# A change to a kernel

A Trainium2 kernel in raw Bass. Each change is traced through the code before it is run; then its result is given, and at the end why.

## The inputs

From the reference program:

~~~python
kernel_name = 'mk_seq_postln_d1_jaxref_r8_44db34'
~~~

The reference program's inputs, by name, type and shape:

~~~text
L0_attn_hidden_states: float32 [2, 1024, 512]
L0_attn_up_w: float32 [128, 512]
L0_attn_gate_w: float32 [128, 512]
L0_attn_local_point: float32 [128]
L0_attn_local_approx_output: float32 [512, 128]
L0_attn_fuse_weight: float32 [512, 128, 6]
L0_attn_discount_factor: float32 [6]
L0_attn_ffn_gate_w: float32 [1248, 512]
L0_attn_ffn_up_w: float32 [1248, 512]
L0_attn_ffn_down_w: float32 [512, 1248]
L0_ffn_c1_w: float32 [16, 512]
L0_ffn_c2_w: float32 [1792, 16]
L0_ffn_w1: float32 [1792, 512]
L0_ffn_w2t: float32 [1792, 512]
~~~

## The kernel

This version passes the check below. Parts that the changes do not touch are left out, as marked.

~~~python
from contextlib import ExitStack, contextmanager
import concourse.bass as bass
from concourse import mybir
F32 = mybir.dt.float32
F16 = mybir.dt.float16
BF16 = mybir.dt.bfloat16
I32 = mybir.dt.int32
U8 = mybir.dt.uint8
ALU = mybir.AluOpType
ACT = mybir.ActivationFunctionType
AX = mybir.AxisListType
P = 128
TOKENS, H, S, G = 2048, 512, 128, 6
F1, F2, RANK, SPARSITY = 1248, 1792, 16, 32
THD, EPS = 2.5, 1e-5
KC = H // P
GT = 512
GROUPS = TOKENS // GT
TPG = GT // P
C1 = -(-F1 // P)
C2 = F2 // P
U1, U2 = C1 // 2, C2 // 2
BLOCKS = F2 // SPARSITY
COPIES = P // RANK
PICK_COLS = 448
PICKS = F2 // PICK_COLS
PB = PICK_COLS // SPARSITY
BPC = P // SPARSITY
W2_SLOT, W1_SLOT = 2 * H, 3 * H
W2_SHIFT = 2 * W2_SLOT
W2_AT = 0
AUX_AT = W2_AT + C2 * W2_SLOT
AUX_WORDS = 2048
W1_AT = AUX_AT + AUX_WORDS
BIG_WORDS = W1_AT + C1 * W1_SLOT
TERMS = G + 1
RING = 3
XT_AT = W2_AT
FUSE_AT = XT_AT + 2 * KC * GT
UG_AT = FUSE_AT + (TERMS + 1) * H
TERM_AT = UG_AT + KC * 2 * S
UNUSED_AT = TERM_AT + TERMS * GT
assert UNUSED_AT + TPG * H <= W1_AT - W1_SLOT
# ... lines 44 to 53 stand in the diff
    def did(self, instruction):
        instruction.then_inc(self.sem, 1)
        self.n += 1
    def settle(self):
        self.engine.wait_ge(self.sem, self.base + self.n)
    @contextmanager
    def loop(self, start, end, per):
# ... lines 61 to 66 left out
def program(nc, x, x_t, ug_t, point, discount, fuse_t, w1_all, c1_rep, c2_rep, w2_all, consts, out):
    ctx = ExitStack()
    with ctx:
        def sb(name, shape, dt):
            return ctx.enter_context(nc.sbuf_tensor(name, shape, dt))
        def sem(name):
            return ctx.enter_context(nc.semaphore(name))
        big = sb("big", [P, 2 * BIG_WORDS], F16)
        big16, big32 = big[:, :], big[:, :].bitcast(F32)
        rows = sb("rows", [P, GROUPS * TPG, H], F32)
        xs = sb("xs", [P, GROUPS * 2 * KC * GT], F16)
        work = sb("work", [P, 2 * 3072], F16)
        work32 = work[:, :].bitcast(F32)
        c2_stack = sb("c2_stack", [P, F2], BF16)
        c1_parts = sb("c1_parts", [P, 2 * KC * P], F16)
# ... lines 82 to 95 stand in the diff
        x_exp, x_scale, x_inv = sc[:, 16:20], sc[:, 20:24], sc[:, 24:28]
        w_max, w_exp, w_scale, w_inv = sc[:, 28:30], sc[:, 30:32], sc[:, 32:34], sc[:, 34:36]
        gate_out, up_out, down_out = sc[:, 36:40], sc[:, 40:44], sc[:, 44:48]
        w1_part_max = sc[:, 36:42]
        spare, hid_out = sc[:, 48:52], sc[:, 52:53]
        factor = sc[:, 53:53 + G]
        c1_part, c1_spare, c1_exp, c1_scale, c1_inv = [sc[:, i:i + 1] for i in range(59, 64)]
# ... lines 103 to 110 left out
        def words(at, n):
            return big32[:, at:at + n]
# ... lines 113 to 115 left out
        def fuse_part(m, part):
            at = 2 * (FUSE_AT + m * H) + part * H
            return big16[:, at:at + H]
        def term_part(m, part, a=0, n=GT):
            at = 2 * (TERM_AT + m * GT) + part * GT + a
# ... lines 121 to 125 left out
        def w1_part(s, k, part):
            at = 2 * W1_AT + k * 2 * H + part * H
            return lambda a, n: big16[:, bass.ds(s * (2 * W1_SLOT) + (at + a), n)]
        def w2_part(c, k, part):
            at = 2 * W2_AT + k * 2 * H + part * H
            return lambda a, n: big16[:, bass.ds(c * (2 * W2_SLOT) + (at + a), n)]
        def x_part16(g, part, kc, a=0, n=GT):
            return xs[:, bass.ds(g * (2 * KC * GT) + ((part * KC + kc) * GT + a), n)]
        act32 = [work32[:, j * GT:(j + 1) * GT] for j in range(2)]
        def act_part(pair, j, part, a=0, n=GT):
            return work[:, bass.ds((pair % 2) * (4 * GT) + (4 * GT + (2 * j + part) * GT + a), n)]
# ... lines 137 to 140 left out
        c2_round = spare_x(GROUPS - 1, 2 * KC * P, F2).bitcast(BF16)
        a32 = AUX_AT
        x1_part = [big16[:, 2 * a32 + i * H:2 * a32 + (i + 1) * H] for i in range(2)]
        a16 = 2 * (a32 + H)
        z_rest = words(a32 + H, P)
        z_hi = big16[:, a16 + 256:a16 + 384].bitcast(BF16)
        z_mid = big16[:, a16 + 384:a16 + 512].bitcast(BF16)
        z_stack = big16[:, a16 + 512:a16 + 640].bitcast(BF16)
# ... lines 149 to 158 stand in the diff
        acc = [bank(f"acc{t}") for t in range(TPG)]
        pick_bank = [pick_a, pick_b]
        fuse_in = [sem(f"fuse_in{i}") for i in range(3)]
        vectors_in, const_in, small_in, c2_in = [sem(n) for n in ("vectors_in", "const_in", "small_in", "c2_in")]
        ug_in = [sem(f"ug_in{kc}") for kc in range(KC)]
        xt_in = [[sem(f"xt_in{g}_{kc}") for kc in range(KC)] for g in range(GROUPS)]
        rows_in = [sem(f"rows_in{g}") for g in range(GROUPS)]
# ... lines 166 to 171 stand in the diff
        x1t_ready, z_ready, score_ready = sem("x1t_ready"), sem("z_ready"), sem("score_ready")
        hid_ready, sparse_ready = sem("hid_ready"), sem("sparse_ready")
        factor_ready, fuse_hi, u_copied, xhi_ready = sem("factor_ready"), sem("fuse_hi"), sem("u_copied"), sem("xhi_ready")
        term_hi, c2_cast = sem("term_hi"), sem("c2_cast")
        point_negated = sem("point_negated")
        sum_copied = sem("sum_copied")
        silu_ready, act_hi = sem("silu_ready"), sem("act_hi")
        w1_hi, w2_hi = sem("w1_hi"), sem("w2_hi")
        x1_hi, x1t_copied, c1_hi = sem("x1_hi"), sem("x1t_copied"), sem("c1_hi")
        act_lo, peak_ready, term_lo = sem("act_lo"), sem("peak_ready"), sem("term_lo")
        fuse_lo = sem("fuse_lo")
        vstep = sem("vstep")
        delta_ready, terms_ready, banks_added = sem("delta_ready"), sem("terms_ready"), sem("banks_added")
        term_scaled, fuse_scaled, c2_rest = sem("term_scaled"), sem("fuse_scaled"), sem("c2_rest")
        max_part, x_scaled, w_scaled, xlo_ready = sem("max_part"), sem("x_scaled"), sem("w_scaled"), sem("xlo_ready")
        w1_lo, w2_lo, swiglu_ready = sem("w1_lo"), sem("w2_lo"), sem("swiglu_ready")
# ... lines 188 to 194 stand in the diff
        W2_PIECES = ((2, 5), (5, 8), (8, 12), (0, 2), (12, C2))
        W2_PLAN = (0, 1, 3, 4, 9, 10, 12, 13, C2)
        N1 = GROUPS * C1
        def added(phase, g, t):
            return TPG * (1 + GROUPS * phase) + TPG * g + (t + 1)
        act_passed, vector_passed, tensor_passed = sem("act_passed"), sem("vector_passed"), sem("tensor_passed")
        FUSE_LOADS = ((0, 3), (3, 6), (6, TERMS))
# ... lines 202 to 205 left out
        def apart(engine, passed):
            engine.sem_inc(passed, 1)
        block = ctx.enter_context(nc.Block())
        @block.sync
        def _(sp):
            for kc in range(KC):
                sp.dma_start(ug[:, kc * 2 * S:(kc + 1) * 2 * S], ug_t[:, kc * 2 * S:(kc + 1) * 2 * S]).then_inc(ug_in[kc], 16)
                sp.dma_start(xt[0][:, kc * GT:(kc + 1) * GT], x_t[:, kc, 0:GT]).then_inc(xt_in[0][kc], 16)
            def load_xt(g):
                for kc in range(KC):
                    sp.dma_start(xt[g % 2][:, kc * GT:(kc + 1) * GT], x_t[:, kc, g * GT:(g + 1) * GT]).then_inc(xt_in[g][kc], 16)
            for dst, src in ((point_sb[:, :], point), (disc_sb[:, :], discount)):
                sp.dma_start(dst, src).then_inc(vectors_in, 16)
            for i, (m0, m1) in enumerate(FUSE_LOADS):
                sp.dma_start(words(FUSE_AT + (m0 + 1) * H, (m1 - m0) * H), fuse_t[:, m0 * H:m1 * H]).then_inc(fuse_in[i], 16)
            sp.dma_start(const_sb[:, :], consts).then_inc(const_in, 16)
            load_xt(1)
            sp.dma_start(c1_raw, c1_rep).then_inc(small_in, 16)
            sp.dma_start(c2_raw, c2_rep).then_inc(c2_in, 16)
            half = C1 // 2 * W1_SLOT
            def load_w1(i):
                sp.dma_start(w1_raw[:, i * half:(i + 1) * half], w1_all[:, i * half:(i + 1) * half]).then_inc(w1_in[i], 16)
            load_w1(0)
            for g in (2, 3):
                sp.wait_ge(delta_pre_ready, g - 1)
                sp.wait_ge(xlo_ready, g - 1)
                load_xt(g)
            load_w1(1)
            sp.wait_ge(taylor_ready, GROUPS * TPG)
            for i, (c0, c1) in enumerate(W2_PIECES):
                if c0 == 0:
                    sp.wait_ge(xlo_ready, GROUPS)
# ... lines 238 to 247 stand in the diff
                sp.dma_start(out[tile * P:(tile + 1) * P, :], rows[:, tile, :]).then_inc(out_done, 16)
# ... lines 249 to 260 stand in the diff
                    if free is not None:
                        pe.wait_ge(banks_added, free(t))
                    if t == 0 or free is not None:
                        apart(pe, tensor_passed)
                    for ap, wp in ((0, 0), (0, 1), (1, 0)):
                        mm = nc.tensor.matmul(acc[t][:, :], act_part(pair, j, ap, t * P, P), weights(wp)(0, H),
                                              start=(first and ap == wp), stop=(last and ap == 1))
                    if done is not None:
                        mm.then_inc(done, 1)
            ug_v = ug.rearrange("p (k s) -> p k s", k=KC)
            def peaks(i, parts, dst):
# ... lines 272 to 274 left out
                for c, part in enumerate(parts):
                    mm = nc.tensor.matmul(dst[:, c * P:(c + 1) * P], part.broadcast_to([P, P]), ident32, start=True, stop=True)
                mm.then_inc(peak_ready, 1)
# ... lines 278 to 289 left out
            def up_and_delta(g):
# ... lines 291 to 293 left out
                for i, (dst, col, done) in enumerate(products if g != 2 else products[::-1]):
# ... lines 295 to 300 left out
                    for kc in range(KC):
                        if g == 0 and col == 0:
                            pe.wait_ge(ug_in[kc], 16)
                        if i == 0:
                            pe.wait_ge(xt_in[g][kc], 16)
                        mm = nc.tensor.matmul(dst[:, :], ug_v[:, kc, col:col + S], xt[g % 2][:, kc * GT:(kc + 1) * GT],
                                              start=(kc == 0), stop=(kc == KC - 1))
                    mm.then_inc(done, 1)
# ... lines 309 to 311 left out
            def taylor(g):
                for m in range(TERMS):
# ... lines 314 to 316 left out
                    for t in range(TPG):
                        if m == 0 and g:
                            pe.wait_ge(sum_copied, (g - 1) * TPG + t + 1)
                        for tp, fp in ((0, 0), (0, 1), (1, 0)):
                            mm = nc.tensor.matmul(acc[t][:, :], term_part(m, tp, t * P, P), fuse_part(m, fp),
                                                  start=(m == 0 and tp == fp), stop=(m == G and tp == 1))
                        if m == G:
                            mm.then_inc(taylor_ready, 1)
                    if m < G:
                        mm.then_inc(term_used, 1)
# ... lines 327 to 332 left out
            def transposes(tile, dst, free):
                pe.wait_ge(x1_lo, tile + 1)
                pe.wait_ge(score_used, free)
                for part in range(2):
                    for kc in range(KC):
                        mm = nc.tensor.transpose(dst[:, :].bitcast(F16)[:, part * H + kc * P:part * H + (kc + 1) * P],
                                                 x1_part[part][:, kc * P:(kc + 1) * P], ident16[:, :])
# ... lines 340 to 345 stand in the diff
                        mm = nc.tensor.matmul(dst[:, 0:P], c1_parts[:, (wp * KC + kc) * P:(wp * KC + kc + 1) * P],
# ... lines 347 to 354 stand in the diff
                for j in range(2):
                    n = g * C1 + u * 2 + j
                    s = (C1 - 1 - j) - u * 2
                    if not (start and j == 0):
                        pe.wait_ge(silu_ready, n)
                    if converted:
                        pe.wait_ge(w1_lo, 3 * n + 1)
                    split_product(pa, lambda part: w1_part(s, 0, part), g).then_inc(gate_ready, 1)
                    if after_gate is not None and j == 0:
                        after_gate()
                    if tile is not None:
                        if j == 1:
                            pe.wait_ge(score_used, tile * PICKS + (PICKS + 1))
# ... lines 368 to 372 left out
                    split_product(pb, lambda part: w1_part(s, 1, part), g).then_inc(up_ready, 1)
                    if tile is not None:
                        if j == 1:
                            pe.wait_ge(score_used, tile * PICKS + (PICKS + 2))
                        scores(tile, 2 * j + 1, pick_b)
            def down(g, u, kind, tile=None):
                before = g * U1 + u - 1
                for j in range(2):
                    m = before * 2 + j
                    slot = (C1 - 1 - j) - (u - 1) * 2 if kind != "last" else 1 - j
                    pe.wait_ge(act_lo, m + 1)
                    first, last = kind == "first" and j == 0, kind == "last" and j == 1
# ... lines 385 to 412 left out
            pe.wait_ge(c2_stacked, 1)
# ... lines 414 to 421 left out
            def second2(g, u, kind, after_first):
                before = g * U2 + u - 1
                for j in range(2):
                    c = (u - 1) * 2 + j if kind != "last" else C2 - 2 + j
                    pe.wait_ge(act_lo, N1 + before * 2 + j + 1)
                    first, last = kind == "first" and j == 0, kind == "last" and j == 1
                    second_product(before + GROUPS * U1, j, lambda part: w2_part(c, 1, part), first, last,
                                   done=sparse_ready if last else None,
# ... lines 430 to 450 stand in the diff
                    for j in range(2):
                        pe.wait_ge(act_lo, before * 2 + j + 1)
                        second_product(before, j, lambda part: w1_part(1 - j, 2, part), False, j == 1,
                                       done=down_ready if j else None)
                        if j == 0:
                            after_third()
                    return
                second2(g, u, kind, after_third)
            pe.wait_ge(w2_lo, 2 * C2 + 4)
            pe.wait_ge(silu_ready, N1)
            pe.wait_ge(swiglu_ready, N1)
            def none():
                pass
            def s(tile, k):
                def go():
                    if k >= 2:
                        pe.wait_ge(score_used, tile * PICKS + (PICKS + k - 1))
# ... lines 468 to 476 left out
            with pe.Fori(0, 2) as g:
                for i in range(2):
                    tile = g * 2 + ((GROUPS - 1) * TPG + i)
                    if i == 0:
                        unit2(g, 1, none, none, none, "first")
                        unit2(g, 2, lambda: transposes(tile, pick_a, tile * PICKS + 3), z2(tile), s(tile, 0), "middle")
                    else:
                        unit2(g, 5, z2(tile), none, s(tile, 0), "middle")
                    unit2(g, 3 * i + 3, s(tile, 1), none, s(tile, 2), "middle")
                    if i == 0:
                        unit2(g, 4, s(tile, 3), none, none, "middle")
# ... lines 488 to 495 stand in the diff
                    unit2(3, 0, none, none, none, "last")
            before = GROUPS * U2 - 1
            pe.wait_ge(act_lo, N1 + before * 2 + 2)
            for t in range(TPG):
                for j in range(2):
                    for ap, wp in ((0, 0), (0, 1), (1, 0)):
                        mm = nc.tensor.matmul(acc[t][:, :], act_part(before + GROUPS * U1, j, ap, t * P, P),
                                              w2_part(C2 - 2 + j, 1, wp)(0, H), start=False, stop=(j == 1 and ap == 1))
                mm.then_inc(sparse_ready, 1)
        @block.scalar
        def _(act):
            act.wait_ge(vectors_in, 16 * 2)
            act.activation(factor, disc_sb[:, :], ACT.Exp, scale=-1.0).then_inc(factor_ready, 1)
            def fuse_high(m):
                if m:
                    act.wait_ge(fuse_lo, m)
                act.activation(fuse_part(m, 0), fuse_raw[m], ACT.Copy, scale=fuse_scale[:, m:m + 1]).then_inc(fuse_hi, 1)
            def x_hi(g, i):
                act.wait_ge(x_scaled, g + 1)
                act.activation(xs[:, bass.ds(g * (2 * KC * GT), KC * GT)], xt[i], ACT.Copy,
                               scale=x_scale[:, bass.ds(g, 1)]).then_inc(xhi_ready, 1)
# ... lines 517 to 524 left out
            def copy_sums(g):
                for t in range(TPG):
                    act.wait_ge(taylor_ready, g * TPG + t + 1)
                    act.activation(rows[:, g * TPG + t, :], acc[t][:, :], ACT.Copy, scale=t_inv[:, g:g + 1]).then_inc(sum_copied, 1)
            def terms_high(g):
# ... lines 530 to 533 left out
                act.activation(term[g * TERMS % RING], u_bank(g)[:, :], ACT.Copy, scale=t_in[:, g:g + 1]).then_inc(u_copied, 1)
                for m in range(TERMS):
# ... lines 536 to 556 left out
                    if g == 3 and m == 4:
                        act.wait_ge(c2_stacked, 1)
# ... lines 559 to 561 left out
            def w1_high(d0, d1):
                for d in range(d0, d1):
                    s = C1 - 1 - d
                    for k in range(3):
                        if d:
                            act.wait_ge(w1_lo, 3 * (d - 1) + k + 1)
                        act.activation(w1_part(s, k, 0)(0, H), w1_raw[:, s * W1_SLOT + k * H:s * W1_SLOT + (k + 1) * H],
                                       ACT.Copy, scale=w_scale[:, 0:1]).then_inc(w1_hi, 1)
# ... lines 570 to 588 left out
            def swiglu(g, u, start=False, tile=None, slots=None):
                pair = g * U1 + u
                for j in range(2):
                    n = g * C1 + u * 2 + j
                    act.wait_ge(gate_ready, n + 1)
                    if not start:
                        act.wait_ge(act_lo, n - 1)
                    apart(act, act_passed)
                    act.activation(act32[j], pa[:, :], ACT.Silu, scale=gate_out[:, bass.ds(g, 1)]).then_inc(silu_ready, 1)
# ... lines 598 to 601 left out
                    act.activation(act_part(pair, j, 0), act32[j], ACT.Copy).then_inc(act_hi, 1)
# ... lines 603 to 609 left out
            def x1_high(tile):
                act.wait_ge(x1_ready, tile + 1)
                apart(act, act_passed)
                act.activation(x1_part[0], rows[:, bass.ds(tile, 1), :].rearrange("p a m -> p (a m)"), ACT.Copy,
                               scale=X1_SCALE).then_inc(x1_hi, 1)
            def x1t_copy(g, t, src):
                act.wait_ge(x1t_ready, g * TPG + (t + 1))
                apart(act, act_passed)
                dst = xs[:, bass.ds(g * (2 * KC * GT), 2 * KC * GT)].rearrange("p (k t) -> p k t", k=2 * KC)
                act.activation(dst[:, :, bass.ds(t * P, P)], src[:, :].bitcast(F16).rearrange("p (k t) -> p k t", k=2 * KC),
                               ACT.Copy).then_inc(x1t_copied, 1)
            def w2_high(c0, c1):
                act.wait_ge(w_scaled, 2)
                with act.Fori(c0, c1) as c:
                    for k in range(2):
                        act.wait_ge(w2_lo, c * 2 + (k + 1))
                        apart(act, act_passed)
                        act.activation(w2_part(c, k, 0)(0, H), big32[:, bass.ds(c * W2_SLOT + (W2_AT + W2_SHIFT + k * H), H)],
                                       ACT.Copy, scale=w_scale[:, 1:2]).then_inc(w2_hi, 1)
# ... lines 629 to 645 left out
            act.wait_ge(w2_lo, 2 * C2 + 4)
            with act.Fori(1, GROUPS - 1) as g:
                with act.Fori(1, U1) as u:
                    swiglu(g, u, tile=g * TPG + u - (TPG + 1))
                swiglu(g + 1, 0)
            with act.Fori(1, U1) as u:
                swiglu(GROUPS - 1, u, tile=u + (GROUPS - 1) * TPG - (TPG + 1))
# ... lines 653 to 664 stand in the diff
                    x1_high(high + (GROUPS - 1) * TPG)
            with act.Fori(0, 2) as g:
# ... lines 667 to 674 stand in the diff
            with act.Fori(2, GROUPS) as g:
                with act.Fori(0, U2) as u:
                    hidden(g, u)
        @block.gpsimd
        def _(pool):
            def low(pair, j, n):
                pool.wait_ge(act_hi, n + 1)
                nc.gpsimd.tensor_tensor(act_part(pair, j, 1), act32[j], act_part(pair, j, 0), ALU.subtract).then_inc(act_lo, 1)
# ... lines 683 to 703 left out
        def _(dve):
            v = nc.vector
            steps = Steps(dve, vstep)
            step, settle = steps.did, steps.settle
            dve.sem_inc(banks_added, TPG * (1 + GROUPS))
            dve.sem_inc(score_used, PICKS)
            dve.sem_inc(w2_lo, 4)
            def power_scales(m, e, s, inv, signal):
# ... lines 712 to 717 left out
                v.tensor_scalar(s, e, -1.0, float((254 + TOP) << 23), ALU.mult, ALU.add).then_inc(signal, 1)
            def take_tile(tile, t, scalar):
                r = rows[:, bass.ds(tile, 1), :].rearrange("p a m -> p (a m)")
                v.scalar_tensor_tensor(out=r, in0=acc[t][:, :], scalar=scalar, in1=r,
                                       op0=ALU.mult, op1=ALU.add).then_inc(banks_added, 1)
# ... lines 723 to 730 left out
            def rest_c2():
                dve.wait_ge(c2_cast, 1)
                v.scalar_tensor_tensor(out=c2_raw, in0=c2_round, scalar=c2_later, in1=c2_raw,
                                       op0=ALU.mult, op1=ALU.add).then_inc(c2_rest, 1)
            def stack_c2():
                dve.wait_ge(c2_cast, 2)
                v.scalar_tensor_tensor(out=c2_stack[:, :], in0=c2_round, scalar=c2_last, in1=c2_raw,
                                       op0=ALU.mult, op1=ALU.add).then_inc(c2_stacked, 1)
            def w1_max(i):
                dve.wait_ge(w1_in[i // 3], 16)
                at = (i // 3 * 5 + i % 3 * 2) * W1_SLOT
# ... lines 742 to 903 left out
            v.tensor_reduce(w_part[:, 0:1], w1_part_max, axis=AX.X, op=ALU.max).then_inc(max_part, 1)
# ... lines 905 to 907 left out
            def swiglu(g, u, j):
                n = g * C1 + u * 2 + j
                dve.wait_ge(up_ready, n + 1)
                dve.wait_ge(silu_ready, n + 1)
                v.scalar_tensor_tensor(out=act32[j], in0=pb[:, :], scalar=up_out[:, bass.ds(g, 1)], in1=act32[j],
                                       op0=ALU.mult, op1=ALU.mult).then_inc(swiglu_ready, 1)
# ... lines 914 to 919 left out
            def moments(g, phase, tiles=range(TPG)):
                for t in tiles:
                    dve.wait_ge(banks_added, added(phase, g, t))
                    apart(dve, vector_passed)
                    step(v.bn_stats(stats[:, t, :], row(g, t)))
                settle()
                apart(dve, vector_passed)
                for t in tiles:
                    step(v.bn_aggr(mv[:, t, :], stats[:, t, :]))
            def normalise(g, signal, tiles=range(TPG)):
                at = slice(tiles[0], tiles[-1] + 1)
                ve_, y_, ya_ = ve[:, at], y[:, at], ya[:, at]
                settle()
                step(v.tensor_scalar(ve_, mv[:, at, 1], EPS, None, ALU.add))
                settle()
                step(v.tensor_scalar(ya_.bitcast(I32), ve_.bitcast(I32), 1, None, ALU.logical_shift_right))
                settle()
                step(v.tensor_scalar(y_.bitcast(I32), ya_.bitcast(I32), -1.0, float(0x5F3759DF), ALU.mult, ALU.add))
                settle()
                for _ in range(NEWTON):
                    step(v.scalar_tensor_tensor(out=ya_, in0=y_, scalar=-0.5, in1=y_, op0=ALU.mult, op1=ALU.mult))
                    settle()
                    step(v.tensor_tensor(ya_, ya_, ve_, ALU.mult))
                    settle()
                    step(v.scalar_tensor_tensor(out=y_, in0=ya_, scalar=1.5, in1=y_, op0=ALU.add, op1=ALU.mult))
                    settle()
                for t in tiles:
                    v.tensor_scalar(row(g, t), row(g, t), mv[:, t, 0:1], y[:, t:t + 1],
                                    ALU.subtract, ALU.mult).then_inc(signal, 1)
            NEWTON = 3
            NORM_STEPS = 2 * TPG + 3 + 3 * NEWTON
            def x1_low(tile):
                dve.wait_ge(x1_hi, tile + 1)
                v.scalar_tensor_tensor(out=x1_part[1], in0=rows[:, bass.ds(tile, 1), :].rearrange("p a m -> p (a m)"),
                                       scalar=X1_SCALE, in1=x1_part[0], op0=ALU.mult, op1=ALU.subtract).then_inc(x1_lo, 1)
            def stack_z(tile, src):
                dve.wait_ge(z_ready, tile + 1)
                z = src[:, 0:P]
                step(v.tensor_copy(z_hi, z))
                settle()
                step(v.scalar_tensor_tensor(out=z_rest, in0=z_hi, scalar=z_later, in1=z, op0=ALU.mult, op1=ALU.add))
                settle()
                step(v.tensor_copy(z_mid, z_rest))
# ... lines 963 to 968 stand in the diff
                b = k % 2
                s = src[:, 0:PICK_COLS].rearrange("p (b j) -> p b j", j=SPARSITY)
                h = hit[b].rearrange("p (b j) -> p b j", j=SPARSITY)
                r = rank[b].rearrange("p (b j) -> p b j", j=SPARSITY)
                dve.wait_ge(score_ready, q + 1)
                step(v.tensor_reduce(block_max[b], s, axis=AX.X, op=ALU.max))
                settle()
                v.tensor_tensor(h, s, block_max[b].unsqueeze(2).broadcast_to([P, PB, SPARSITY]), ALU.is_equal).then_inc(score_used, 1)
# ... lines 977 to 984 stand in the diff
                    for k in range(2):
                        dve.wait_ge(w2_hi, c * 2 + (k + 1))
                        v.scalar_tensor_tensor(out=w2_part(c, k, 1)(0, H), in0=big32[:, bass.ds(c * W2_SLOT + (W2_AT + W2_SHIFT + k * H), H)],
                                               scalar=w_scale[:, 1:2], in1=w2_part(c, k, 0)(0, H),
                                               op0=ALU.mult, op1=ALU.subtract).then_inc(w2_lo, 1)
            def w2_max(i):
# ... lines 991 to 994 left out
            def w2_peak():
                settle()
                v.tensor_reduce(w_part[:, 2:3], w2_part_max, axis=AX.X, op=ALU.max).then_inc(max_part, 1)
# ... lines 998 to 1004 left out
            for u in range(U1):
                for j in range(2):
# ... lines 1007 to 1026 left out
                        w2_max(3)
                        w2_max(4)
                        w2_peak()
                    if u == U1 - 1:
                        w2_low(W2_PLAN[2 * j + 1], W2_PLAN[2 * j + 2])
            for j in range(2):
                w2_low(W2_PLAN[4 + 2 * j], W2_PLAN[5 + 2 * j])
# ... lines 1034 to 1042 stand in the diff
                if nxt is not None:
                    x1_low(nxt)
# ... lines 1045 to 1051 stand in the diff
                normalise(g - 1, x1_ready)
                swiglu(g, 1, 1)
                x1_low(g * TPG - TPG)
                with steps.loop(2, U1, TILE_STEPS) as u:
                    unit1(g, u, (g - 1) * TPG + (u - 2), (g - 1) * TPG + (u - 1))
            dve.wait_ge(w2_lo, 2 * C2 + 4)
            for g in range(GROUPS):
                dve.wait_ge(rows_in[g], 16)
            take(0, down_ready, down_out[:, 0:1])
            with steps.loop(1, GROUPS - 1, NORM_STEPS + TPG * TILE_STEPS) as g:
                group1(g)
# ... lines 1063 to 1120 stand in the diff
                moments(3, 2, [t])
            normalise(3, rows_out)
INPUTS = ["x", "x_t", "ug_t", "point", "discount", "fuse_t", "w1_all", "c1_rep", "c2_rep", "w2_all", "consts"]
def constants():
    import numpy as np
    c = np.zeros((P, CONST_COLS), np.float32)
    for p in range(P):
        piece = p // RANK
# ... lines 1129 to 1136 stand in the diff
           L0_ffn_c1_w, L0_ffn_c2_w, L0_ffn_w1, L0_ffn_w2t):
    import numpy as np
    import concourse.bacc as bacc
    from concourse import mybir as _mybir
    from concourse.bass_utils import run_bass_kernel_spmd
    a = np.asarray
    X = a(L0_attn_hidden_states).reshape(TOKENS, H)
# ... lines 1144 to 1155 left out
    arrays = {
# ... lines 1157 to 1160 left out
        "discount": np.tile(a(L0_attn_discount_factor).reshape(1, G), (P, 1)),
        "fuse_t": fuse.transpose(1, 2, 0).reshape(S, -1),
        "w1_all": np.stack([gate, up, down], axis=2).reshape(P, -1),
        "c1_rep": np.tile(a(L0_ffn_c1_w).T.reshape(KC, P, RANK).transpose(1, 0, 2), (1, 1, COPIES)).reshape(P, -1),
        "c2_rep": np.tile(a(L0_ffn_c2_w).T, (COPIES, 1)),
# ... lines 1166 to 1175 left out
~~~

## The check

Each version is built for the chip and then run in the instruction-level simulator with its race detector on. The run must end, and the outputs must be finite and agree with the reference within bounds. A version can fail by a data race, a semaphore race, a deadlock, NaN or inf, wrong values, a read of memory that it has not written, or a refusal by the build. The simulator fills memory that was never written with NaN and refuses most reads of bytes that still belong to an earlier tile.

## Change 1, to the kernel above

~~~diff
--- before.py
+++ after.py
@@ -44,10 +44,10 @@
 TOP = 13
 X1_SCALE = 2.0 ** 9
 HID_SCALE = 2.0 ** -17
-CONST_COLS = 4 + SPARSITY + P
+CONST_COLS = 5 + SPARSITY + P
 PEAK_PARTS = (2, 3, 5, 7, 9, 10, 11)
 PEAK_X1, PEAK_W1, PEAK_W2 = 2, GROUPS + 1, GROUPS + 2
-LOWER = 2.0 ** 34
+SPREAD_TILES = GROUPS * TPG + 1
 class Steps:
     def __init__(self, engine, sem):
         self.engine, self.sem, self.base, self.n = engine, sem, 0, 0
@@ -82,14 +82,14 @@
         const_sb = sb("const_sb", [P, CONST_COLS], F32)
         ident16 = sb("ident16", [P, P], F16)
         rev16 = sb("rev16", [P, SPARSITY], F16)
-        winner = sb("winner", [P, GROUPS * TPG, BLOCKS], U8)
         point_sb = sb("point_sb", [P, 1], F32)
         disc_sb = sb("disc_sb", [P, G], F32)
         sc = sb("sc", [P, 64], F32)
         small = sb("small", [P, 44], F32)
         z_later, z_last, c2_later, c2_last = [const_sb[:, i:i + 1] for i in range(4)]
-        rev32 = const_sb[:, 4:4 + SPARSITY]
-        ident32 = const_sb[:, 4 + SPARSITY:4 + SPARSITY + P]
+        own_rank = const_sb[:, 4:5]
+        rev32 = const_sb[:, 5:5 + SPARSITY]
+        ident32 = const_sb[:, 5 + SPARSITY:5 + SPARSITY + P]
         x_part, peak = sc[:, 0:4], sc[:, 5:8]
         w2_part_max = sc[:, 0:5]
         w_part = sc[:, 8:12]
@@ -149,10 +149,13 @@
         hit = [big16[:, a16 + 640 + i * PICK_COLS:a16 + 640 + (i + 1) * PICK_COLS] for i in range(2)]
         rank = [big16[:, a16 + 1536 + i * PICK_COLS:a16 + 1536 + (i + 1) * PICK_COLS] for i in range(2)]
         block_max = [words(a32 + H + 1216 + i * 16, PB) for i in range(2)]
-        lower16 = words(a32 + H + 1248, P // 2).bitcast(BF16)
-        assert a32 + H + 1248 + P // 2 <= W1_AT
-        mask_at = 2 * (W1_AT + 5 * W1_SLOT)
-        mask = big16[:, mask_at:mask_at + TPG * 2 * P].bitcast(BF16)
+        winner = big16[:, a16 + 2496:a16 + 2496 + 2 * P]
+        turned = big16[0:BLOCKS, a16 + 2752:a16 + 2752 + P]
+        assert a16 + 2752 + P <= 2 * W1_AT
+        def spread(g, c):
+            at = 2 * (W1_AT + 7 * W1_SLOT) + c * GT
+            return big16[:, bass.ds((g % 2) * (-8 * W1_SLOT) + at, GT)]
+        spread_rows = nc.dram_tensor("spread_rows", [BLOCKS, SPREAD_TILES * P], F16).ap()
         def bank(name):
             return ctx.enter_context(nc.psum_tensor(name, [P, 512], F32))
         pa, pb, pick_a, pick_b = bank("pa"), bank("pb"), bank("pick_a"), bank("pick_b")
@@ -166,6 +169,10 @@
         w1_in = [sem("w1_in0"), sem("w1_in1")]
         w2_in = [sem(f"w2_in{i}") for i in range(5)]
         out_done = sem("out_done")
+        spread_out = sem("spread_out")
+        spread_in = [sem(f"spread_in{g}") for g in range(GROUPS)]
+        turned_free = sem("turned_free")
+        winner_ready, winner_turned, turned_copied = sem("winner_ready"), sem("winner_turned"), sem("turned_copied")
         u_ready, delta_pre_ready, taylor_ready = sem("u_ready"), sem("delta_pre_ready"), sem("taylor_ready")
         term_used, delta_sized = sem("term_used"), sem("delta_sized")
         gate_ready, up_ready, down_ready = sem("gate_ready"), sem("up_ready"), sem("down_ready")
@@ -188,7 +195,7 @@
         x1_ready, x1_lo, z_stacked, score_used = sem("x1_ready"), sem("x1_lo"), sem("z_stacked"), sem("score_used")
         c1_scaled, c1_lo = sem("c1_scaled"), sem("c1_lo")
         f_scaled, t_scaled = sem("f_scaled"), sem("t_scaled")
-        c2_stacked, mask_ready, rows_out = sem("c2_stacked"), sem("mask_ready"), sem("rows_out")
+        c2_stacked, masked, rows_out = sem("c2_stacked"), sem("masked"), sem("rows_out")
         W1_BEFORE = 2
         W1_BEFORE_UP = {(0, 0): (2, 3), (0, 1): (3, 4), (1, 0): (4, 5), (1, 1): (5, 6), (2, 0): (6, 7), (2, 1): (7, 8), (3, 0): (9, 10)}
         W1_AFTER_UP = {(2, 1): (8, 9)}
@@ -238,10 +245,41 @@
                 if c1 == C2:
                     sp.wait_ge(w1_lo, 3 * C1)
                 sp.dma_start(w2_raw[:, c0 * W2_SLOT:c1 * W2_SLOT], w2_all[:, c0 * W2_SLOT:c1 * W2_SLOT]).then_inc(w2_in[i], 16)
-            for g in range(GROUPS - 1):
+            sp.sem_inc(turned_free, 1)
+            def store_turned(i):
+                sp.wait_ge(turned_copied, i + 1)
+                sp.dma_start(spread_rows[:, i * P:(i + 1) * P], turned).then_inc(spread_out, 16)
+                sp.wait_ge(spread_out, 16 * (i + 1))
+                sp.sem_inc(turned_free, 1)
+            def load_spread(g):
+                at = 2 * (W1_AT + 7 * W1_SLOT) - (g % 2) * 8 * W1_SLOT
+                dst = big16[:, at:at + C2 * GT].rearrange("p (c t) -> p c t", c=C2)
+                src = spread_rows[:, (g * TPG + 1) * P:((g + 1) * TPG + 1) * P].rearrange("(c b) t -> b c t", b=BPC)
+                for b in range(BPC):
+                    sp.dma_start(dst[b * SPARSITY:(b + 1) * SPARSITY, :, :],
+                                 src[b:b + 1, :, :].broadcast_to([SPARSITY, C2, GT])).then_inc(spread_in[g], 16)
+            def store_rows(g):
                 sp.wait_ge(rows_out, TPG * (g + 1))
                 sp.dma_start(out[g * GT:(g + 1) * GT, :].rearrange("(t p) m -> p t m", p=P),
                              rows[:, g * TPG:(g + 1) * TPG, :]).then_inc(out_done, 16)
+            LAST = GROUPS - 1
+            for i in range(LAST * TPG):
+                store_turned(i)
+            sp.wait_ge(gate_ready, LAST * C1 + 7)
+            load_spread(0)
+            sp.wait_ge(hid_ready, 1)
+            load_spread(1)
+            store_turned(LAST * TPG)
+            store_turned(LAST * TPG + 1)
+            sp.wait_ge(masked, C2)
+            load_spread(2)
+            store_rows(0)
+            for i in range(LAST * TPG + 2, SPREAD_TILES):
+                store_turned(i)
+            sp.wait_ge(masked, 2 * C2)
+            load_spread(3)
+            for g in range(1, LAST):
+                store_rows(g)
             for t in range(TPG):
                 tile = (GROUPS - 1) * TPG + t
                 sp.wait_ge(rows_out, tile + 1)
@@ -249,12 +287,12 @@
             sp.wait_ge(out_done, 16 * (GROUPS - 1 + TPG))
         @block.tensor
         def _(pe):
-            def split_product(dst, weights, g, stop=True):
+            def split_product(dst, weights, g):
                 apart(pe, tensor_passed)
                 for kc in range(KC):
                     for wp, xp in ((0, 0), (0, 1), (1, 0)):
                         mm = nc.tensor.matmul(dst[:, :], weights(wp)(kc * P, P), x_part16(g, xp, kc),
-                                              start=(kc == 0 and wp == xp), stop=(stop and kc == KC - 1 and wp == 1))
+                                              start=(kc == 0 and wp == xp), stop=(kc == KC - 1 and wp == 1))
                 return mm
             def second_product(pair, j, weights, first, last, done=None, free=None):
                 for t in range(TPG):
@@ -340,6 +378,7 @@
                 mm.then_inc(x1t_ready, 1)
             def z_product(tile, g, t, dst, free):
                 pe.wait_ge(score_used, free)
+                turn_winner(tile, dst)
                 pe.wait_ge(x1t_copied, tile + 1)
                 for kc in range(KC):
                     for wp, xp in ((0, 0), (0, 1), (1, 0)):
@@ -347,8 +386,14 @@
                                               x_part16(g, xp, kc, t * P, P),
                                               start=(kc == 0 and wp == xp), stop=(kc == KC - 1 and wp == 1))
                 mm.then_inc(z_ready, 1)
+            def turn_winner(i, dst):
+                pe.wait_ge(winner_ready, i + 1)
+                nc.tensor.transpose(dst[:, :].bitcast(F16)[:, H:H + P],
+                                    winner[:, bass.ds(((i + 1) % 2) * P, P)], ident16[:, :]).then_inc(winner_turned, 1)
             def scores(tile, k, dst):
                 pe.wait_ge(z_stacked, tile + 1)
+                if k == 1:
+                    pe.wait_ge(turned_copied, tile + 1)
                 nc.tensor.matmul(dst[:, 0:PICK_COLS], z_stack, c2_stack[:, k * PICK_COLS:(k + 1) * PICK_COLS],
                                  start=True, stop=True).then_inc(score_ready, 1)
             def unit1(g, u, tile=None, start=False, converted=False, after_gate=None):
@@ -430,21 +475,15 @@
                                    free=(lambda t: added(2, g - 1, t)) if first else None)
                     if j == 0:
                         after_first()
-            def hidden(dst, c, g, unit, j):
+            def hidden(dst, c, g):
                 apart(pe, tensor_passed)
-                split_product(dst, lambda part: w2_part(c, 0, part), g, stop=False)
-                if j == 0:
-                    pe.wait_ge(mask_ready, unit + 1)
-                for t in range(TPG):
-                    mm = nc.tensor.matmul(dst[:, t * P:(t + 1) * P], mask[:, (t * 2 + j) * P:(t * 2 + j + 1) * P],
-                                          lower16, start=False, stop=(t == TPG - 1))
-                mm.then_inc(hid_ready, 1)
+                split_product(dst, lambda part: w2_part(c, 0, part), g).then_inc(hid_ready, 1)
             def unit2(g, u, after_first, after_hidden, after_third, kind, start=False, by_tile=False):
                 for j, dst in enumerate((pa, pb)):
                     n = g * C2 + u * 2 + j
                     if not start:
-                        pe.wait_ge(act_hi, N1 + n - 1)
-                    hidden(dst, u * 2 + j, g, g * U2 + u, j)
+                        pe.wait_ge(masked, n - 1)
+                    hidden(dst, u * 2 + j, g)
                     (after_first, after_hidden)[j]()
                 if kind == "phase 1":
                     before = GROUPS * U1 - 1
@@ -488,8 +527,10 @@
                         transposes(tile + 1, pick_a, tile * PICKS + (PICKS + 3))
                     else:
                         unit2(g + 1, 0, s(tile, 3), none, none, "last")
+            def last_winner():
+                turn_winner(GROUPS * TPG, pick_b)
             for g in (2, 3):
-                unit2(g, 1, none, none, none, "first")
+                unit2(g, 1, none, last_winner if g == 2 else none, none, "first")
                 with pe.Fori(2, U2) as u:
                     unit2(g, u, none, none, none, "middle")
                 if g == 2:
@@ -653,12 +694,11 @@
             def hidden(g, u, high=None, copy=None):
                 for j in range(2):
                     n = g * C2 + u * 2 + j
-                    act.wait_ge(hid_ready, n + 1)
+                    act.wait_ge(masked, n + 1)
                     act.wait_ge(act_lo, N1 + n - 1)
                     apart(act, act_passed)
-                    act.activation(act32[j], (pa, pb)[j][:, :], ACT.Relu, scale=HID_SCALE)
-                    act.activation(act_part(GROUPS * U1 + g * U2 + u, j, 0), (pa, pb)[j][:, :], ACT.Relu,
-                                   scale=HID_SCALE).then_inc(act_hi, 1)
+                    act.activation(act_part(GROUPS * U1 + g * U2 + u, j, 0), act32[j], ACT.Relu, scale=HID_SCALE)
+                    act.activation(act32[j], act32[j], ACT.Relu, scale=HID_SCALE).then_inc(act_hi, 1)
                     if copy is not None and j == 0:
                         x1t_copy(GROUPS - 1, copy, pick_a)
                 if high is not None:
@@ -667,8 +707,8 @@
                 hidden(g, 0)
                 hidden(g, 1, high=g * 2)
                 hidden(g, 2, copy=g * 2)
-                hidden(g, 3)
-                hidden(g, 4, high=g * 2 + 1)
+                hidden(g, 3, high=g * 2 + 1)
+                hidden(g, 4)
                 x1t_copy(GROUPS - 1, g * 2 + 1, pick_a)
                 hidden(g, 5)
                 hidden(g, 6)
@@ -963,6 +1003,10 @@
                 settle()
                 v.scalar_tensor_tensor(out=z_stack, in0=z_mid, scalar=z_last, in1=z_rest,
                                        op0=ALU.mult, op1=ALU.add).then_inc(z_stacked, 1)
+            def copy_turned(i, src):
+                dve.wait_ge(winner_turned, i + 1)
+                dve.wait_ge(turned_free, i + 1)
+                v.tensor_copy(turned, src[:, :].bitcast(F16)[0:BLOCKS, H:H + P]).then_inc(turned_copied, 1)
             Z_STEPS, PICK_STEPS = 3, 3
             def pick(tile, k, src):
                 q = tile * PICKS + k
@@ -977,8 +1021,11 @@
                 dve.wait_ge(score_used, PICKS + q + 1)
                 step(v.tensor_tensor(r, h, rev16[:, :].unsqueeze(1).broadcast_to([P, PB, SPARSITY]), ALU.mult))
                 settle()
-                step(v.tensor_reduce(winner[:, bass.ds(tile, 1), k * PB:(k + 1) * PB].rearrange("p a b -> p (a b)"), r,
-                                     axis=AX.X, op=ALU.max))
+                last = v.tensor_reduce(winner[:, bass.ds((tile % 2) * P + k * PB, PB)], r, axis=AX.X, op=ALU.max)
+                if k == PICKS - 1:
+                    last.then_inc(winner_ready, 1)
+                else:
+                    step(last)
             def w2_low(c0, c1):
                 dve.wait_ge(w_scaled, 2)
                 with dve.Fori(c0, c1) as c:
@@ -1034,9 +1081,11 @@
                 swiglu(1, 0, j)
                 w2_low(W2_PLAN[5 + 2 * j], W2_PLAN[6 + 2 * j])
             dve.wait_ge(w2_lo, 2 * C2 + 4)
-            step(v.tensor_scalar(lower16, ident32, -LOWER, None, ALU.mult))
+            v.tensor_scalar(winner.rearrange("p (a c) -> p a c", a=2), ident32.unsqueeze(1).broadcast_to([P, 2, P]),
+                            0.0, None, ALU.mult).then_inc(winner_ready, 1)
             def unit1(g, u, tile, nxt=None):
                 stack_z(tile, pick_b)
+                copy_turned(tile, pick_b)
                 pick(tile, 0, pick_a)
                 swiglu(g, u, 0)
                 pick(tile, 1, pick_b)
@@ -1045,7 +1094,7 @@
                 pick(tile, 2, pick_a)
                 swiglu(g, u, 1)
                 pick(tile, 3, pick_b)
-            TILE_STEPS = Z_STEPS + PICKS * PICK_STEPS
+            TILE_STEPS = Z_STEPS + PICKS * PICK_STEPS - 1
             def group1(g):
                 moments(g - 1, 1)
                 swiglu(g, 1, 0)
@@ -1063,58 +1112,63 @@
                 unit1(g + 1, 0, g * TPG - 1)
                 take(g, down_ready, down_out[:, bass.ds(g, 1)])
             group1(GROUPS - 1)
-            def make_mask(g, u):
-                if not (isinstance(g, int) and isinstance(u, int) and g == u == 0):
-                    dve.wait_ge(hid_ready, (g * U2 + u) * 2)
-                shape = [P, TPG, 2 * BPC, SPARSITY]
-                v.tensor_tensor(mask.rearrange("p (t b j) -> p t b j", t=TPG, b=2 * BPC),
-                                rev16[:, :].unsqueeze(1).unsqueeze(1).broadcast_to(shape),
-                                winner[:, bass.ds(g * TPG, TPG), bass.ds(u * (2 * BPC), 2 * BPC)].unsqueeze(3).broadcast_to(shape),
-                                ALU.not_equal).then_inc(mask_ready, 1)
+            def mask_hidden(g, u):
+                if isinstance(u, int) and u == 0:
+                    dve.wait_ge(spread_in[g], 16 * BPC)
+                for j in range(2):
+                    n = g * C2 + u * 2 + j
+                    dve.wait_ge(hid_ready, n + 1)
+                    dve.wait_ge(act_lo, N1 + n - 1)
+                    apart(dve, vector_passed)
+                    v.scalar_tensor_tensor(out=act32[j], in0=spread(g, u * 2 + j), scalar=own_rank, in1=(pa, pb)[j][:, :],
+                                           op0=ALU.is_equal, op1=ALU.mult).then_inc(masked, 1)
             tile = (GROUPS - 1) * TPG - 1
             settle()
-            dve.wait_ge(up_ready, N1)
-            make_mask(0, 0)
             stack_z(tile, pick_b)
-            for k in range(PICKS):
-                pick(tile, k, pick_bank[k % 2])
-            make_mask(0, 1)
+            copy_turned(tile, pick_b)
+            pick(tile, 0, pick_a)
+            pick(tile, 1, pick_b)
+            mask_hidden(0, 0)
+            pick(tile, 2, pick_a)
+            pick(tile, 3, pick_b)
             take(GROUPS - 1, down_ready, down_out[:, GROUPS - 1:GROUPS])
-            def picked_units(g, norm):
+            def picked_units(g, phase):
+                settle()
+                moments((GROUPS - 1, 0)[g], phase)
+                mask_hidden(g, 1)
+                normalise((GROUPS - 1, 0)[g], (x1_ready, rows_out)[g])
                 for i in range(2):
                     tile = g * 2 + ((GROUPS - 1) * TPG + i)
-                    if g or i:
-                        make_mask(g, 3 * i + 1)
                     if i == 0:
-                        norm()
-                    else:
-                        pick(tile - 1, 3, pick_b)
-                    x1_low(tile)
-                    make_mask(g, 3 * i + 2)
+                        x1_low(tile)
+                    mask_hidden(g, 2 * i + 2)
                     stack_z(tile, pick_b)
+                    copy_turned(tile, pick_b)
+                    if i:
+                        mask_hidden(g, 5)
                     pick(tile, 0, pick_a)
-                    make_mask(g, 3 * i + 3)
                     pick(tile, 1, pick_b)
+                    mask_hidden(g, 3 * i + 3)
+                    if i == 0:
+                        x1_low(tile + 1)
                     pick(tile, 2, pick_a)
-                make_mask(g + 1, 0)
-                pick(tile, 3, pick_b)
+                    if i:
+                        mask_hidden(g + 1, 0)
+                    pick(tile, 3, pick_b)
                 take(g, sparse_ready, hid_out)
-            def norm_phase1():
-                moments(GROUPS - 1, 1)
-                normalise(GROUPS - 1, x1_ready)
-            def norm_phase2(g):
-                moments(g, 2)
-                normalise(g, rows_out)
-            picked_units(0, norm_phase1)
-            picked_units(1, lambda: norm_phase2(0))
-            settle()
+            picked_units(0, 1)
+            picked_units(1, 2)
             for g in (2, 3):
-                make_mask(g, 1)
-                norm_phase2(g - 1)
+                settle()
+                moments(g - 1, 2)
+                mask_hidden(g, 1)
+                normalise(g - 1, rows_out)
+                if g == 2:
+                    copy_turned(GROUPS * TPG, pick_b)
                 with dve.Fori(2, U2) as u:
-                    make_mask(g, u)
+                    mask_hidden(g, u)
                 if g == 2:
-                    make_mask(3, 0)
+                    mask_hidden(3, 0)
                     take(2, sparse_ready, hid_out)
             for t in range(TPG):
                 take(3, sparse_ready, hid_out, [t])
@@ -1129,8 +1183,9 @@
         for at, cut in ((0, piece // 3), (2, piece % 3)):
             c[p, at] = -1.0 if cut >= 1 else 0.0
             c[p, at + 1] = -1.0 if cut == 2 else 0.0
-    c[:, 4:4 + SPARSITY] = np.arange(SPARSITY, 0, -1)
-    c[:, 4 + SPARSITY:] = np.eye(P)
+    c[:, 4] = SPARSITY - np.arange(P) % SPARSITY
+    c[:, 5:5 + SPARSITY] = np.arange(SPARSITY, 0, -1)
+    c[:, 5 + SPARSITY:] = np.eye(P)
     return c
 def kernel(L0_attn_hidden_states, L0_attn_up_w, L0_attn_gate_w, L0_attn_local_point, L0_attn_local_approx_output,
            L0_attn_fuse_weight, L0_attn_discount_factor, L0_attn_ffn_gate_w, L0_attn_ffn_up_w, L0_attn_ffn_down_w,
~~~

### Trace

1. The diff, in order.
 - Constants: `CONST_COLS` 5+32+128, `SPREAD_TILES`=17, `LOWER` gone.
 - Buffers: the U8 `winner` tensor becomes two 128-column F16 slots in AUX. `turned` (56 partitions) is new, and `lower16` and `mask` go. `spread(g,c)` lies in the W1 slots, and `spread_rows` in DRAM.
 - Semaphores: `spread_out`, `spread_in[4]`, `turned_free`, `winner_ready`, `winner_turned`, `turned_copied`, `masked`.
 - SP: stores, broadcast loads and row stores.
 - PE: `turn_winner`; `scores` k=1 waits; `hidden` loses its mask matmuls.
 - ACT: `hidden` reads `act32`; the second `high` moves to unit 3.
 - DVE: `copy_turned`, `mask_hidden`, new order, `TILE_STEPS` 14.
 - Host: `own_rank` column.

2. AUX layout. Relative to a16, `rank` ends at 2432 and `block_max[1]` at 2464+28=2492. `winner` is 2496..2752 and `turned` 2752..2880. The limit 2*W1_AT is a16+3072, so nothing overlaps. Raw W2 runs up to W1_AT and covers AUX, but the first `winner` write follows `dve.wait_ge(w2_lo, 2 * C2 + 4)`, where `lower16` was written. Raw data there has been converted by then.

3. Are all turned bytes written? The initial `tensor_scalar` zeroes both slots, columns 56..127 included, and raises `winner_ready` to 1. `turn_winner(0)` reads slot 1, all zero. Tile T writes slot T%2; turn T+1 reads (T+2)%2, the same slot. The last turn, 16, reads slot 0+1=1, and tile 15 wrote slot 1. Counts: turn i waits i+1, which is the initial 1 plus tiles 0..i-1. The increment sits only on the k=3 reduce, but the `settle()` before it covers the reduces of k=0..2. Tile T's pick overwrites what turn T-1 read; its scores come behind z T on PE, so that closes.

4. Step counts. The z stack gives 3 and four picks give 12, less the uncounted last reduce: 14, equal to `TILE_STEPS`. Could `rank[1]` be rewritten before the uncounted reduce has read it? The next tile's `stack_z` waits `z_ready`, behind `turn_winner`, which waits on that reduce. Closed.

5. PSUM bank `pick_b`. The transpose fills f16 columns 512..639, bytes 1024..1279; z fills bytes 0..511. z's first matmul clears written-bits over the bank, yet the Trainium skill's PSUM page says only bits are cleared and data stays. DVE runs `stack_z` (waits `z_ready`) before `copy_turned`, so its read does not meet the z matmuls. Score k=1 would overwrite those bytes (448 fp32 columns), and it waits `turned_copied >= tile+1`. Turn 16 has no z behind it, and no later write goes to `pick_b`.

6. DRAM round trip. `store_turned(i)` waits `turned_copied i+1`, then the full `spread_out`, then frees. `copy_turned(i)` needs `turned_free i+1`: 1 initially plus i stores. Each DMA is waited on before the next shares the semaphore. `spread_in[g]` gets 4×16=64=16*BPC. Group g loads columns of turns 4g+1..4g+4: g=0 1..4, g=1 5..8 (stores 0..11 done), g=2 9..12 (12 and 13 done), g=3 13..16 (all done).

7. Spread placement. C2*GT is 7168 f16 = 3584 words. Even groups start at slot 7 and end at 9.33; odd ones start at slot 3 and end at 5.33. Does PE still read weights there? `gate_ready >= 37` is group 3, u=3, j=0; the second products of u=0 (slots 9, 8) and u=1 (7, 6) stand before it, and the tensor-engine page has matmuls complete in program order. Slots 5..3 are finished by the first `hid_ready`; the remaining phase-1 product reads only slots 1, 0. Reload 2 waits `masked` 14 and reload 3 waits 28, the full group counts. Closed.

8. Values. Row c*128+p belongs to block 4c+p//32; the load puts row "(c b)" with b on partitions 32b..32b+31. The winner value is 32-index and `own_rank` is 32-p%32. Equality keeps the product, else 0, and Relu follows. One PSUM input, an F32 pointer scalar and an F32 output to SBUF are all legal on DVE.

9. `act32` handoff. DVE writes n after `act_lo` N1+n-1, so item n-2 has been read by Pool. ACT waits `masked n+1`. PE rewrites `pa`/`pb` after `masked n-1`, the reader two items earlier. The `act_part` reuse still follows from `hid_ready`, implied by `masked`.

10. ACT's first Relu reads `act32[j]` and the second overwrites it in place, with no wait between. Is that a race? It is a write after a read of the same elements, and the pages describe ACT's queue as strict FIFO. The second does not read anything the first wrote. `act_hi` on the second follows both. The skill gives no rule against this form, while its stale cases are reads after writes; some doubt remains.

11. Deadlock, entry. DVE: z 11, copy 11, picks 0 and 1, then `mask_hidden(0,0)`. In the old order all four picks of tile 11 preceded `make_mask(0,1)`, so PE issues those scores before its unit (0,1). SP needs copy 11, already issued, then `gate_ready` 37. No cycle; the exact hooks are left out.

12. Deadlock, middle, g=0 i=0. PE unit 2 needs `masked` 3, and `x1_low(12)` precedes mask 2. Unit 3's score 1 needs `masked` 5, given by mask 2. Score 3 in unit 4 needs 7, given by mask 3 before pick 3. `x1_low(13)` follows mask 3, matching ACT's `hidden(g, 3, high=...)`. For i=1, mask 5 precedes pick 1, whose score is behind `masked` 11. Mask (1,0) precedes pick 3: PE's hidden (1,0) j=0, score 3, then j=1 need only `masked` 14 and pick 1. Closed.

13. Deadlock, end. For g=1, mask (2,0) waits load 2, which needs copy 13 and `masked` 14, both earlier. `store_rows(0)` needs `rows_out` 4, issued before copy 14. `turn_winner(16)` follows hidden (2,1) and copy 16 follows mask (2,1); mask (3,0) then waits load 3, needing only that and `masked` 28.

14. Forecast. No buffer, count or order breaks in the printed lines. The riskiest new access is the spread DMA over live W1 slots, closed by `gate_ready` 37 and `hid_ready` 1. The in-place Relu pair and the left-out PE hooks are the residual doubt. The version is expected to pass.

Verdict before the run: it passes the check (chance of passing: 77 in 100).

### Result

The version passed the check.

## Why change 1 passed

A near version failed with a data race:

~~~text
PsumBankConflict: PSUM bank conflict (core 0): DVE READ(pick_b) and the earlier PE WRITE(pick_b) both use PSUM bank 3, partitions 0-31, and nothing orders them: the earlier instruction is PE instruction #880 and engine DVE is only synchronized with PE instructions through #879.
Prior Instruction I-1530 :  PE Matmult wait:S[winner_ready]>=R[PE_tmp_1385] out=[dt.float16@pick_b_set+512:[[1024, 56], [1, 128]]] in=[dt.float16@ident16_set:[[128, 128], [1, 128]], dt.float16@big_set+32248:[[63488, 128], [1, 56]]] start_tensor_calc=True stop_tensor_calc=True is_transpose=True tile_size=(128, 64) tile_position=(0, 0)  update:S[winner_turned]++1
[cut]
~~~

From that version to this one (the hunks that bear on the fault; 5 others are left out):

~~~diff
--- before.py
+++ after.py
@@ -379,4 +379,5 @@
             def z_product(tile, g, t, dst, free):
                 pe.wait_ge(score_used, free)
+                turn_winner(tile, dst)
                 pe.wait_ge(x1t_copied, tile + 1)
                 for kc in range(KC):
@@ -386,9 +387,8 @@
                                               start=(kc == 0 and wp == xp), stop=(kc == KC - 1 and wp == 1))
                 mm.then_inc(z_ready, 1)
-                turn_winner(tile, dst)
             def turn_winner(i, dst):
                 pe.wait_ge(winner_ready, i + 1)
-                nc.tensor.transpose(dst[:, :].bitcast(F16)[0:BLOCKS, H:H + P],
-                                    winner[:, bass.ds(((i + 1) % 2) * BLOCKS, BLOCKS)], ident16[:, :]).then_inc(winner_turned, 1)
+                nc.tensor.transpose(dst[:, :].bitcast(F16)[:, H:H + P],
+                                    winner[:, bass.ds(((i + 1) % 2) * P, P)], ident16[:, :]).then_inc(winner_turned, 1)
             def scores(tile, k, dst):
                 pe.wait_ge(z_stacked, tile + 1)
~~~

The easiest place to break was bank `pick_b`. It holds z in fp32 columns 0 to 127 and the turned winner at f16 columns 512 to 639. `z_product` calls `turn_winner(tile, dst)` before the z matmuls, and the last of those carries `mm.then_inc(z_ready, 1)`. Matmuls start and complete in program order (TensorE page), so `stack_z`, which waits on `z_ready`, reads with both writes finished. The z matmul's start clears written-bits and not data (PSUM page), so the turned bytes survive until `copy_turned`. `scores` at k == 1 waits on `turned_copied` before it overwrites them.

The near version called `turn_winner(tile, dst)` after the `z_ready` increment. Its message shows that order: the transpose I-1530 is PE instruction #880, and DVE is synchronized only through #879, likely the last z matmul. The DVE read of `pick_b` is likely the z read in `stack_z`; the message does not print it. The columns differ, but the bank and partitions 0-31 are the same. The PSUM page says such a pair of two engines collides at any address within the bank and quadrant, so on a chip the near version risks wrong data and status 1004 (not run).

The trace in hindsight. The forecast was right. Step 5 came closest to deciding it, with the turned bytes surviving the z start and the k == 1 wait. It asked only whether DVE's read meets the z matmuls, not whether `stack_z` meets the transpose; step 4 states the order that closes this ("`z_ready`, behind `turn_winner`") but uses it for `rank`. The real risk was therefore closed only in part.

The recount gives 14 steps per tile, 2492 and 3072 for the layout, `gate_ready` 37, reload counts 14 and 28, and 64 for `spread_in`.

Step 11 rested on left-out PE lines and on the old order. The pass settles its deadlock doubt and, for the checker only, step 10's in-place Relu doubt.

To carry over. When a second matmul or transpose is put into a PSUM bank and quadrant that another engine reads, check that the reader's waits cover the last PE write there before the read, even where the columns differ. Check too that the next overwrite waits for the second result to be copied out.
